# A change to a kernel

A Trainium2 kernel in raw Bass. Each change is traced through the code before it is run; then its result is given, and at the end why.

## The inputs

The reference program's inputs, by name, type and shape:

~~~text
L0_attn_hidden_states: float32 [4, 512, 512]
L0_attn_q_weight: float32 [512, 512]
L0_attn_q_scale: float32 [512]
L0_attn_k_weight: float32 [128, 512]
L0_attn_k_scale: float32 [128]
L0_attn_v_weight: float32 [128, 512]
L0_attn_v_scale: float32 [128]
L0_attn_o_weight: float32 [512, 512]
L0_attn_o_scale: float32 [512]
L0_ffn_w1: float32 [1792, 512]
L0_ffn_mean_w1: float32 [1792, 512]
L0_ffn_w2: float32 [512, 1792]
L0_ffn_mean_w2: float32 [512, 1792]
L0_ffn_w3: float32 [1792, 512]
L0_ffn_mean_w3: float32 [1792, 512]
~~~

## The kernel

This version passes the check below. Parts that the changes do not touch are left out, as marked.

~~~python
import numpy as np
import concourse.bass as bass
from concourse import mybir
from contextlib import ExitStack
FP32 = mybir.dt.float32
FP32R = mybir.dt.float32r
BF16 = mybir.dt.bfloat16
I32 = mybir.dt.int32
I8 = mybir.dt.int8
ALU = mybir.AluOpType
ACT = mybir.ActivationFunctionType
AX = mybir.AxisListType
P = 128
BATCH, SEQ, HID = 4, 512, 512
HEADS, KV_HEADS = 32, 8
HEAD_DIM = HID // HEADS
REP = HEADS // KV_HEADS
GROUPS = BATCH * KV_HEADS
INTER = 1792
KT = HID // P
TT = SEQ // P
NT = BATCH * TT
IT = INTER // P
QT, KTILE, VTILE, OT = 0, 4, 5, 6
WTILES = 10
BIT_IN = 768
EPS = 1e-5
FLT_MAX = float(np.finfo(np.float32).max)
GUARD = 1e6
SHIFT_MAX = 3e38
STACK = 96
SHIFT_ROW = 64
def positive(eng, sem, value):
    if not isinstance(value, int) or value > 0:
        eng.wait_ge(sem, value)
def settle(eng):
    eng.nop(nofuse=True)
Y_RING = 4
RING = 4
class Chain:
    def __init__(self, eng, sem):
        self.eng, self.sem, self.base, self.k, self.saved = eng, sem, 0, 0, 0
    def link(self, ins):
        ins.then_inc(self.sem, 1)
        self.k += 1
        self.eng.wait_ge(self.sem, self.base + self.k)
    def enter(self, i, per):
        self.saved, self.per = self.base + self.k, per
        self.base, self.k = self.saved + i * per, 0
    def leave(self, times):
        assert self.k == self.per, (self.k, self.per)
        self.base, self.k = self.saved + times * self.per, 0
def decoder_layer(nc, x, q_w, q_s, k_w, k_s, v_w, v_s, o_w, o_s, w1, m1, w2, m2, w3, m3, out):
    ctx = ExitStack()
    def sem(name):
        return ctx.enter_context(nc.semaphore(name))
    def sems(name, n):
        return [sem(f"{name}{i}") for i in range(n)]
    def region(scope):
        return lambda name, shape, dt=FP32: scope.enter_context(nc.sbuf_tensor(name, shape, dt))
    q_dram = nc.dram_tensor("q_parts", [GROUPS, 2, HEAD_DIM, REP, SEQ], FP32, kind="Internal").ap()
    k_dram = nc.dram_tensor("k_stack", [GROUPS, 4 * HEAD_DIM, SEQ], FP32, kind="Internal").ap()
    fac_dram = nc.dram_tensor("factors", [2, WTILES, P], FP32, kind="Internal").ap()
    u_dram = nc.dram_tensor("weighted_values", [BATCH, KT, 2 * REP, 2 * HEAD_DIM, SEQ], FP32, kind="Internal").ap()
    rec_dram = nc.dram_tensor("reciprocals", [BATCH, HEADS, SEQ], FP32, kind="Internal").ap()
    x1_dram = nc.dram_tensor("residual", [NT, P, HID], FP32, kind="Internal").ap()
# ... lines 67 to 79 left out
    wn, mn = stage[0::2], stage[1::2]
    v_sb = mid("v_sb", [P, GROUPS, TT, HEAD_DIM])
    with ExitStack() as scope:
        sb = region(scope)
        x_sb = sb("x_sb", [P, NT, HID])
        w_sgn = sb("w_sgn", [P, WTILES, HID], BF16)
        w_nat = sb("w_nat", [P, WTILES, HID])
        signs = sb("signs_qkv", [P, KT, BIT_IN], FP32R)
        scl = sb("scl", [P, WTILES])
        wstat = sb("wstat", [P, 6, WTILES])
        stats = sb("stats", [P, NT, 6])
        mv = sb("mv", [P, NT, 2])
# ... lines 92 to 101 left out
    with ExitStack() as scope:
        sb = region(scope)
        q_slot = [sb(f"q_slot{s}", [STACK, REP, SEQ], FP32R) for s in range(4)]
        k_slot = [sb(f"k_slot{s}", [STACK, SEQ], FP32R) for s in range(4)]
        v_slot = [sb(f"v_slot{s}", [P, TT, 32]) for s in range(2)]
        nmx = [sb(f"nmx{s}", [P, REP * TT]) for s in range(2)]
        shift = [sb(f"shift{s}", [REP * TT, 2, P], FP32R) for s in range(2)]
# ... lines 109 to 142 left out
    psum = ctx.enter_context(nc.psum_tensor("psum", [P, 8, 512], FP32))
    BANK = [psum[:, i, :] for i in range(8)]
# ... lines 145 to 149 left out
    sgn_ok = sem("sgn_ok")
    sgnT_ok = sem("sgnT_ok")
    signs_ok = sem("signs_ok")
    fac_out = sem("fac_out")
    fac_in = sem("fac_in")
    stat_ch = sem("stat_ch")
    rstd_ok = sem("rstd_ok")
    dve_ch = sem("dve_ch")
    xn_ok = sems("xn_ok", 2)
    xT_ok = sems("xT_ok", 2)
    xh_ok = sems("xh_ok", 2)
    xl_ok = sems("xl_ok", 2)
    q_mm = sem("q_mm")
    yq_ok = sem("yq_ok")
# ... lines 164 to 172 left out
    cleared = sem("cleared")
    slot_init = sem("slot_init")
    vs_ok = sem("vs_ok")
    s_mm = sem("s_mm")
# ... lines 177 to 230 left out
    WEIGHT_SETS = ((QT, 4), (KTILE, 2), (OT, 4))
    LAST_G = GROUPS - 1
    GATE, UP, DOWN = 0, 1, 2
    NORM_STEP = KT + TT
    LAG = 4
    MT = KTILE + 2
    CREDIT = 4
    S_AHEAD = 14
    S_USES = GROUPS * 8
    SUMS_STEP = (0, 3)
    ATTENDED_STEP = (2, 0)
    SPLIT_STEP = (2, 1)
    MEANS_STEP = (2, 1)
    PROJECT_STEPS = [(2, 2), (2, 3), (3, 0), (3, 1)]
    NORM_TILES = (1, 2)
    MEAN_BANK = 0
    def att_bank(b, n):
        return n if isinstance(b, int) else 6 + n % 2
    def norm_bank(b, n):
        return (6, 7, 6, 7)[n] if isinstance(b, int) else (6, 7, GATE, UP)[n]
    block = ctx.enter_context(nc.Block())
    def load_group(eng, g, s, done):
        for copy in range(2):
            eng.dma_start(q_slot[s][32 * copy:32 * copy + 32].bitcast(FP32),
                         q_dram[bass.ds(g, 1)].rearrange("o l d j t -> (o l d) j t")
                         ).then_inc(done, 16)
        eng.dma_start(k_slot[s][0:SHIFT_ROW].bitcast(FP32),
                     k_dram[bass.ds(g, 1)].rearrange("o r t -> (o r) t")).then_inc(done, 16)
    @block.sync
    def _(sp):
# ... lines 261 to 274 left out
        with sp.Fori(0, 2) as i:
            for p in range(2):
                b = 2 * i + p
                for m in range(5):
                    for part, (src, ready) in enumerate(((q_hi, qh_ok), (q_lo, ql_ok))):
                        sp.wait_ge(ready, (0, CREDIT)[part] + 5 * b + m + 1)
                        if m < 4:
# ... lines 282 to 286 left out
                        else:
                            for copy in range(2):
                                r = (2 * part + copy) * HEAD_DIM
                                dst = k_dram[bass.ds(8 * b, 8), r:r + HEAD_DIM, :]
                                sp.dma_start(dst, src[:, m, :].bitcast(FP32)).then_inc(part_out[m], 16)
        def load_shift(g, s):
            for part, ready in enumerate((sh_hi, sh_lo)):
                sp.wait_ge(ready, g + 1)
                sp.dma_start(q_slot[s][SHIFT_ROW + part:SHIFT_ROW + part + 1].bitcast(FP32).rearrange("o j (t c) -> o (j t) c", c=P),
                             shift[s % 2][:, part, :].bitcast(FP32)).then_inc(shift_in[s], 16)
        def store_values(g, s):
            sp.wait_ge(u_ok, g + 1)
            sp.dma_start(u_dram.rearrange("b k r c t -> (b k r c) t")[bass.ds(P * g, P)], u_sb[s % 2][:]
                         ).then_inc(u_out[s % 2], 16)
        sp.wait_ge(v_ok, BATCH)
        for m in range(5):
            sp.wait_ge(part_out[m], (BATCH + 1) * 64)
        sp.wait_ge(slot_init, 14)
        load_shift(0, 0)
        def load_tile(e, dst, sources, done):
            for k in range(2):
                sp.dma_start(dst[:, k, :], sources[k][bass.ds(e * P, P), :]).then_inc(done, 16)
            sp.dma_start(dst[:, 2, :].rearrange("p (t c) -> p t c", c=P),
                         sources[2][:, bass.ds(e * P, P)].rearrange("(t p) c -> p t c", p=P)).then_inc(done, 16)
        def load_sums(b):
            settle(sp)
            for k in range(KT):
                sp.dma_start(sums[2 * REP * TT * k:2 * REP * TT * (k + 1)],
                             u_dram[bass.ds(b, 1), k, :, HEAD_DIM, :].rearrange("o r (q t) -> (o r) q t", q=TT)
                             ).then_inc(sums_in, 16)
        def load_batch(b):
            sp.dma_start(x1[:], x[bass.ds(b, 1)].rearrange("o (t p) c -> (o p) t c", p=P)).then_inc(x_again, 16)
            for kt in range(KT):
                sp.dma_start(an[:, kt, :], u_dram[bass.ds(b, 1), kt].rearrange("o r c t -> (o r) c t")[:, 0:HEAD_DIM, :]
                             ).then_inc(an_in, 16)
        def load_reciprocals(b):
            sp.wait_ge(rec_ok, b + 1)
            settle(sp)
            sp.dma_start(rec_dram[bass.ds(b, 1)].rearrange("o h (q t) -> (o h q) t", q=TT), sums[:]).then_inc(rec_out, 16)
            sp.wait_ge(rec_out, 16 * (b + 1))
            settle(sp)
            for kt in range(KT):
                heads = rec_dram[bass.ds(b, 1), 2 * REP * kt:2 * REP * (kt + 1), :].rearrange("o h t -> (o h) t")
                sp.dma_start(al[:, kt, :].bitcast(FP32), heads.unsqueeze(1).to_broadcast([2 * REP, HEAD_DIM, SEQ])
                             ).then_inc(an_in, 16)
        def sp_steps(i, first=False, last=False):
            for s in range(4):
                g = 4 * i + s
                if s % 2 == 0 and not last:
                    h = s // 2
                    if not first:
                        sp.wait_ge(fsum_ok, 3 * (2 * i + h - 1))
                        sp.wait_ge(fsgn_ok, 3 * (2 * i + h - 1))
                        settle(sp)
                    load_tile(2 * i + h, wn[h], (w1, w3, w2), fw_in[h])
                    load_tile(2 * i + h, mn[h], (m1, m3, m2), fw_in[h])
                if not (last and s > 0):
                    positive(sp, t_mm, 16 * g)
                    load_group(sp, g + 3, (s + 3) % 4, slot_in[(s + 3) % 4])
                if not (last and s == 3):
                    load_shift(g + 1, (s + 1) % 4)
                if last and s == 0:
                    for p in range(2):
                        sp.wait_ge(u_out[p], 16 * KV_HEADS // 2)
                    load_sums(0)
                    load_batch(0)
                if last and s == 1:
                    load_reciprocals(0)
                if last and s >= 2:
                    if s == 2:
                        sp.wait_ge(fsum_ok, 3 * IT)
                        sp.wait_ge(fsgn_ok, 3 * IT)
                    for e in range(2 * (s - 2), 2 * (s - 1)):
                        load_tile(e, stage[e], (m1, m3, m2), m_in[e])
                if not (first and s == 0):
                    store_values(g - 1, s + 3)
        sp_steps(0, first=True)
        with sp.Fori(1, GROUPS // 4 - 1) as i:
            sp_steps(i)
        sp_steps(GROUPS // 4 - 1, last=True)
        store_values(LAST_G, 3)
        def store_residual(b):
            sp.wait_ge(x1_ok, 4 * (b + 1))
            settle(sp)
            sp.dma_start(x1_dram[bass.ds(4 * b, 4)].rearrange("t p c -> p t c"), x1[:]).then_inc(x1_out, 16)
        for e in range(RING, IT):
            sp.wait_ge(wT_mm, 3 * (e - RING + 1))
            load_tile(e, stage[e % RING], (m1, m3, m2), m_in[e % RING])
        store_residual(0)
        for p in range(2):
            sp.wait_ge(u_out[p], 16 * GROUPS // 2)
        def finish_batch(b):
            settle(sp)
            sp.wait_ge(x1_out, 16 * (b + 1))
            settle(sp)
            sp.dma_start(res[:], x1_dram[bass.ds(4 * b, TT)].rearrange("t p c -> p t c")).then_inc(res_in, 16)
            for t in range(TT):
                sp.wait_ge(res_ok, CREDIT + 4 * b + t + 1)
                settle(sp)
                sp.dma_start(out[bass.ds(b, 1), t * P:(t + 1) * P, :].rearrange("o p c -> (o p) c"),
                             res[:, t, :]).then_inc(out_done, 16)
        sp.wait_ge(wT_mm, 3 * IT)
        with sp.Fori(0, BATCH - 1) as b:
            load_sums(b + 1)
            sp.wait_ge(x2T_mm, 4 * (b + 1))
            settle(sp)
            sp.wait_ge(x1_out, 16 * (b + 1))
            settle(sp)
            sp.wait_ge(xn2_ok, 4 * (b + 1))
            settle(sp)
            sp.wait_ge(o_mm, 4 * (b + 1))
            settle(sp)
            load_batch(b + 1)
            load_reciprocals(b + 1)
            store_residual(b + 1)
            finish_batch(b)
            sp.wait_ge(out_done, 64 * (b + 1))
            settle(sp)
        finish_batch(BATCH - 1)
        sp.wait_ge(out_done, 64 * BATCH)
    @block.gpsimd
    def _(pool):
        nc.gpsimd.memset(ident[:], 0.0).then_inc(const_ok, 1)
        pool.wait_ge(const_ok, 1)
        nc.gpsimd.affine_select(out=ident[:], in_=ident[:], compare_op=ALU.not_equal, fill=1.0, base=0,
                                pattern=[[-1, P]], channel_multiplier=1).then_inc(const_ok, 1)
        pool.wait_ge(const_ok, 2)
        nc.gpsimd.tensor_copy(ident16[:], ident[:]).then_inc(const_ok, 1)
        nc.gpsimd.memset(half[:], -0.5).then_inc(const_ok, 1)
        nc.gpsimd.memset(ones[:], 1.0).then_inc(const_ok, 1)
        pool.wait_ge(const_ok, 5)
        pool.wait_ge(stat_ch, 2 * NT + 1)
        nc.gpsimd.tensor_tensor(rstd[:], ve[:], half[:], ALU.pow).then_inc(rstd_ok, 1)
        for p in range(2):
            pool.wait_ge(xn_ok[p], 8)
        for s in range(4):
            nc.gpsimd.memset(q_slot[s][SHIFT_ROW:STACK].bitcast(FP32), 0.0).then_inc(slot_init, 1)
        for m in range(5):
            pool.wait_ge(part_out[m], 2 * 64)
        for g in range(3):
            load_group(nc.gpsimd, g, g, first_in[g])
        def clear_shift(g, s):
            settle(pool)
            nc.gpsimd.memset(q_slot[s][SHIFT_ROW:SHIFT_ROW + 2].bitcast(FP32), 0.0).then_inc(cleared, 1)
        def fill_values(g, s):
            settle(pool)
            nc.gpsimd.tensor_copy(v_slot[s][:, :, 0:HEAD_DIM],
                                  v_sb[:, bass.ds(g, 1), :, :].rearrange("p o t d -> p (o t) d")).then_inc(vs_ok, 1)
        pool.wait_ge(slot_init, 14)
        pool.wait_ge(v_ok, BATCH)
        fill_values(0, 0)
        fill_values(1, 1)
        def pool_steps(i, first=False, last=False):
            for s in range(4):
                g = 4 * i + s
                if s % 2 == 1 and not last:
                    h = s // 2
                    pool.wait_ge(vs_ok, g + 1)
                    settle(pool)
                    pool.wait_ge(fw_in[h], 96 * (i + 1))
                    nc.gpsimd.tensor_tensor(wn[h][:], wn[h][:], mn[h][:], ALU.subtract).then_inc(fd_ok, 1)
                    pool.wait_ge(fd_ok, 2 * i + h + 1)
                if not (first and s == 0):
                    if not (last and s > 0):
                        pool.wait_ge(t_mm, 16 * g)
                        pool.wait_ge(vs_ok, g + 1)
                        clear_shift(g + 3, (s + 3) % 4)
                    if not (last and s == 3):
                        pool.wait_ge(pv_mm, 4 * g)
                        if not (last and s > 0):
                            pool.wait_ge(cleared, g)
                        fill_values(g + 1, (s + 1) % 2)
        pool_steps(0, first=True)
        with pool.Fori(1, GROUPS // 4 - 1) as i:
            pool_steps(i)
        pool_steps(GROUPS // 4 - 1, last=True)
        def norm_factor(b):
            pool.wait_ge(ve2_ok, b + 1)
            nc.gpsimd.tensor_tensor(rstd2[:], ve2[:], half[:, 0:TT], ALU.pow).then_inc(rstd2_ok, 1)
        norm_factor(0)
        def split_down(b, e, src, parity):
            n = IT * b + e
            pool.wait_ge(d_mm, CREDIT + n - 1)
            settle(pool)
            nc.gpsimd.tensor_copy(dh[parity][:], w2T[:, bass.ds(src, 1), :].rearrange("p o c -> p (o c)")
                                  ).then_inc(dh_ok, 1)
        pool.wait_ge(wT_ok, 3 * IT)
        with pool.Fori(0, BATCH - 1) as b:
            for e in range(LAG + NORM_STEP + 1):
                split_down(b, e, e, e % 2)
            norm_factor(b + 1)
            for e in range(LAG + NORM_STEP + 1, IT):
                split_down(b, e, e, e % 2)
        with pool.Fori(0, IT // 2) as i:
            for p in range(2):
                split_down(BATCH - 1, 2 * i + p, 2 * i + p, p)
    @block.scalar
    def _(act):
        act.nop(nofuse=True).then_inc(silu_ok, CREDIT)
        act.nop(nofuse=True).then_inc(yq_ok, CREDIT)
        def load_weight(src, t0, tiles, done):
            act.dma_start(w_nat[:, t0:t0 + tiles, :], src.rearrange("(t p) c -> p t c", p=P)).then_inc(done, 16)
        load_weight(q_w, QT, 4, w_in[0])
        load_weight(k_w, KTILE, 1, w_in[1])
        load_weight(v_w, VTILE, 1, w_in[1])
        load_weight(o_w, OT, 4, w_in[2])
        for src, t0, tiles in ((q_s, QT, 4), (k_s, KTILE, 1), (v_s, VTILE, 1), (o_s, OT, 4)):
            act.dma_start(scl[:, t0:t0 + tiles], src.rearrange("(t p) -> p t", p=P),
                          allow_slow_non_contiguous=True).then_inc(scl_in, 16)
        for n, (t0, tiles) in enumerate(WEIGHT_SETS):
            act.wait_ge(wstat_ok, n + 1)
            for m in range(t0, t0 + tiles):
                nc.scalar.activation(w_sgn[:, m, :], w_nat[:, m, :], ACT.Sign,
                                     scale=wstat[:, 2, m:m + 1]).then_inc(sgn_ok, 1)
            for m in range(t0, t0 + tiles):
                act.wait_ge(sgnT_ok, m + 1)
                dst = signs[:, :, m * P:(m + 1) * P] if m < OT else signs_o[:, :, (m - OT) * P:(m - OT + 1) * P]
                src = BANK[m % 4].bitcast(BF16)[:, 0:HID].rearrange("p (t c) -> p t c", c=P)
                nc.scalar.activation(dst, src, ACT.Copy).then_inc(signs_ok, 1)
        act.wait_ge(wstat_ok, 5)
        def scale_tile(b, m, slot):
            n = MT * b + m
            act.wait_ge(q_mm, n + 1)
            act.wait_ge(yg_ok, CREDIT + n + 1 - Y_RING)
            nc.scalar.activation(yq[slot], BANK[4 + m % 3], ACT.Copy, scale=wstat[:, 3, m:m + 1]).then_inc(yq_ok, 1)
        def hi_tile(b, m):
            act.wait_ge(yg_ok, CREDIT + MT * b + m + 1)
            act.wait_ge(part_out[m], 64 * (b + 1))
            nc.scalar.activation(q_hi[:, m, :], g_alt[m % 2][:], ACT.Copy).then_inc(qh_ok, 1)
        def values_out(b):
            act.wait_ge(vT_mm, CREDIT + b + 1)
            nc.scalar.activation(v_sb[:, bass.ds(KV_HEADS * b, KV_HEADS), :, :],
                                 BANK[7].rearrange("p (t h d) -> p h t d", t=TT, d=HEAD_DIM), ACT.Copy).then_inc(v_ok, 1)
        with act.Fori(0, 2) as i:
            for p in range(2):
# ... lines 522 to 534 left out
        def hi_attended(b, kt):
            act.wait_ge(aT_ok, 4 * b + kt + 1)
            positive(act, o_mm, 4 * b)
            nc.scalar.activation(ah[:, kt, :], an[:, kt, :], ACT.Copy).then_inc(ah_ok, 1)
        def hi_norm(b, kt):
            act.wait_ge(x2T_mm, 4 * b + kt + 1)
            positive(act, u_mm, IT * b)
            nc.scalar.activation(fxh[:, kt, :], BANK[norm_bank(b, kt)], ACT.Copy).then_inc(fxh_ok, 1)
        def act_steps(i, first=False, last=False):
            base = 4 * i
            for s in range(4):
                g = base + s
                for kt in range(TT):
                    for j in range(REP):
                        act.wait_ge(t_mm, 16 * g + 4 * kt + j + 1)
                        if j == 0:
                            positive(act, pv_mm, 4 * g + kt - 3)
                        nc.scalar.activation(probs[kt][:, j, :], BANK[4 + j % 2], ACT.Exp,
                                             scale=HEAD_DIM ** -0.5).then_inc(exp_ok, 1)
                        if kt == 0 and j == REP - 1 and not (first and s == 0):
                            reused = None if first and s < 3 else 4 * 2 * base + 16 * ((s - 3) // 2 + 1)
                            copy_u(g - 1, s - 1, reused)
                    if last and (s, kt) == SPLIT_STEP:
                        for k in range(KT):
                            hi_attended(0, k)
                    if s % 2 == 1 and kt > 0 and not last:
                        e = 2 * i + s // 2
                        act.wait_ge(fd_ok, e + 1)
                        nc.scalar.activation(sgn[:, bass.ds(e, 1), kt - 1, :].rearrange("p o c -> p (o c)"),
                                             wn[s // 2][:, kt - 1, :], ACT.Sign).then_inc(fsgn_ok, 1)
        def copy_u(g, s, reused):
            act.wait_ge(pv_mm, 4 * g + 4)
            if reused is not None:
                act.wait_ge(u_out[s % 2], reused)
            nc.scalar.activation(u_sb[s % 2][:], BANK[6], ACT.Copy).then_inc(u_ok, 1)
        act_steps(0, first=True)
        with act.Fori(1, GROUPS // 4 - 1) as i:
            act_steps(i)
        act_steps(GROUPS // 4 - 1, last=True)
        copy_u(LAST_G, 3, 16 * (GROUPS // 2 - 1))
        def weights_out(e):
            for k, dst in enumerate((w1T, w3T, w2T)):
                act.wait_ge(wT_mm, 3 * e + k + 1)
                nc.scalar.activation(dst[:, e, :], BANK[3 * (e % 2) + k], ACT.Copy).then_inc(wT_ok, 1)
        for p in range(2):
            act.wait_ge(u_out[p], 16 * GROUPS // 2)
        for e in range(IT - 1):
            weights_out(e)
            if e + 1 in NORM_TILES:
                n = 2 * NORM_TILES.index(e + 1)
                hi_norm(0, n)
                hi_norm(0, n + 1)
        weights_out(IT - 1)
        def hi_gate_up(n, src, parity):
            if n is not None:
                act.wait_ge(u_mm, n - 1)
            for k, w in enumerate((w1T, w3T)):
                nc.scalar.activation(wh[parity][:, k, :], w[:, bass.ds(src, 1), :].rearrange("p o c -> p (o c)"),
                                     ACT.Copy).then_inc(wh_ok, 1)
        def act_tile(b, e, nxt, p):
            n = IT * b + e
            act.wait_ge(g_mm, n + 1)
            act.wait_ge(hl_ok, CREDIT + n)
            nc.scalar.activation(gate[:], BANK[GATE], ACT.Silu).then_inc(silu_ok, 1)
            act.wait_ge(h_ok, CREDIT + n + 1)
            act.wait_ge(d_mm, CREDIT + n - 1)
            nc.scalar.activation(hh[p][:], gate[:], ACT.Copy).then_inc(hh_ok, 1)
            if nxt is not None:
                hi_gate_up(n + 2, nxt, p)
        act.wait_ge(wT_ok, 3 * IT)
        for p in range(2):
            hi_gate_up(None, p, p)
        with act.Fori(0, BATCH - 1) as b:
            for e in range(IT):
                act_tile(b, e, (e + 2) % IT, e % 2)
                if LAG <= e < LAG + KT:
                    hi_attended(b + 1, e - LAG)
            for kt in range(KT):
                hi_norm(b + 1, kt)
        with act.Fori(0, IT // 2 - 1) as i:
            for p in range(2):
                act_tile(BATCH - 1, 2 * i + p, 2 * i + p + 2, p)
        for e in range(IT - 2, IT):
            act_tile(BATCH - 1, e, None, e % 2)
    @block.vector
    def _(dve):
        dve.nop(nofuse=True).then_inc(h_ok, CREDIT)
        dve.nop(nofuse=True).then_inc(yg_ok, CREDIT)
        dve.nop(nofuse=True).then_inc(ql_ok, CREDIT)
        dve.nop(nofuse=True).then_inc(xl_ok[0], CREDIT)
        dve.nop(nofuse=True).then_inc(xl_ok[1], CREDIT)
        dve.nop(nofuse=True).then_inc(hl_ok, CREDIT)
        dve.nop(nofuse=True).then_inc(res_ok, CREDIT)
        v = nc.vector
        chain = Chain(dve, dve_ch)
        def token_stats(b):
            dve.wait_ge(x_in[b], 16)
            for t in range(TT * b, TT * (b + 1)):
                v.bn_stats(stats[:, t, :], x_sb[:, t, :]).then_inc(stat_ch, 1)
        for n, (t0, tiles) in enumerate(WEIGHT_SETS):
            token_stats(n)
            c = slice(t0, t0 + tiles)
            dve.wait_ge(w_in[n], (16, 32, 16)[n])
            chain.link(v.tensor_reduce(wstat[:, 0, c], w_nat[:, c, :], AX.X, ALU.add, apply_absolute_value=True))
            chain.link(v.tensor_scalar(wstat[:, 1, c], wstat[:, 0, c], 1.0 / HID, 1e-8, ALU.mult, ALU.max))
            v.reciprocal(wstat[:, 2, c], wstat[:, 1, c]).then_inc(wstat_ok, 1)
        token_stats(BATCH - 1)
        dve.wait_ge(stat_ch, NT)
        for t in range(NT):
            v.bn_aggr(mv[:, t, :], stats[:, t, :]).then_inc(stat_ch, 1)
        dve.wait_ge(stat_ch, 2 * NT)
        v.tensor_scalar(ve[:], mv[:, :, 1], EPS, None, ALU.add).then_inc(stat_ch, 1)
        dve.wait_ge(scl_in, 64)
        chain.link(v.tensor_tensor(wstat[:, 5, :], wstat[:, 1, :], scl[:], ALU.mult))
        v.tensor_scalar(wstat[:, 3, :], wstat[:, 5, :], -FLT_MAX, FLT_MAX, ALU.max, ALU.min).then_inc(wstat_ok, 1)
        chain.link(v.tensor_scalar(wstat[:, 0, :], wstat[:, 5, :], 0.0, 0.0, ALU.mult, ALU.is_equal))
        v.tensor_scalar(wstat[:, 4, :], wstat[:, 0, :], -1.0, 1.0, ALU.mult, ALU.add).then_inc(wstat_ok, 1)
        dve.wait_ge(sgnT_ok, WTILES)
        for s in range(4):
            v.memset(k_slot[s][SHIFT_ROW:STACK].bitcast(FP32), 0.0).then_inc(slot_init, 1)
        for s in range(2):
            v.memset(v_slot[s][:, :, HEAD_DIM:], 1.0).then_inc(slot_init, 1)
        dve.wait_ge(slot_init, 6)
        for s in range(4):
            v.memset(k_slot[s][SHIFT_ROW:SHIFT_ROW + 2].bitcast(FP32), 1.0).then_inc(slot_init, 1)
        dve.wait_ge(wstat_ok, 5)
        dve.wait_ge(rstd_ok, 1)
        def norm(i, p):
            for t in range(TT):
                tile = 4 * (2 * i + p) + t
                dve.wait_ge(xT_ok[p], CREDIT + 4 * i)
                v.tensor_scalar(xn[p][:, t, :], x_sb[:, bass.ds(tile, 1), :].rearrange("p o c -> p (o c)"),
                                mv[:, bass.ds(tile, 1), 0:1].rearrange("p o c -> p (o c)"),
                                rstd[:, bass.ds(tile, 1)], ALU.subtract, ALU.mult).then_inc(xn_ok[p], 1)
        def guard(b, m, slot):
            y, alt, mask = yq[slot], g_alt[m % 2][:], g_mask[m % 2][:]
            dve.wait_ge(yq_ok, CREDIT + MT * b + m + 1)
            if m == 1:
                dve.wait_ge(vT_mm, CREDIT + b)
            else:
                dve.wait_ge(ql_ok, CREDIT + 5 * b + max(m - 1, 0))
            v.tensor_scalar(alt, y, GUARD, -GUARD, ALU.min, ALU.max)
            v.tensor_scalar(mask, y, wstat[:, 4, m:m + 1], 0.0, ALU.mult, ALU.is_equal).then_inc(mask_ok, 1)
            if m > 0:
                lo_tile(b, m - 1)
            dve.wait_ge(mask_ok, MT * b + m + 1)
            settle(dve)
            v.copy_predicated(alt, mask, y).then_inc(yg_ok, 1)
        def lo_tile(b, m):
            dve.wait_ge(qh_ok, 5 * b + m + 1)
            v.tensor_tensor(q_lo[:, m, :], g_alt[m % 2][:], q_hi[:, m, :].bitcast(FP32), ALU.subtract).then_inc(ql_ok, 1)
        with dve.Fori(0, 2) as i:
            for p in range(2):
                norm(i, p)
            for p in range(2):
                for kt in range(KT):
                    dve.wait_ge(xh_ok[p], 4 * i + kt + 1)
                    v.tensor_tensor(xl[p][:, kt, :], BANK[kt], xh[p][:, kt, :].bitcast(FP32),
                                    ALU.subtract).then_inc(xl_ok[p], 1)
            for p in range(2):
                for m in range(MT):
                    guard(2 * i + p, m, (MT * p + m) % Y_RING)
        def maxima(base, nn):
            rel, j, half_tile = nn // 8, nn % 8 // 2, nn % 2
            c = j * TT + 2 * half_tile
            dve.wait_ge(s_mm, 8 * base + nn + 1)
            pair = psum[:, 2 * half_tile:2 * half_tile + 2, :]
            v.tensor_reduce(nmx[rel % 2][:, c:c + 2], pair, AX.X, ALU.max, negate=True).then_inc(s_max, 1)
        def split_shift(g, s, reused):
            dve.wait_ge(mT_ok, g + 1)
            if reused is not None:
                dve.wait_ge(shift_in[(s + 2) % 4], reused)
            src = BANK[7][0:REP * TT, 0:P]
            v.tensor_scalar(shift[s % 2][:, 0, :], src, -SHIFT_MAX, SHIFT_MAX, ALU.max, ALU.min).then_inc(sh_hi, 1)
            dve.wait_ge(sh_hi, g + 1)
            v.scalar_tensor_tensor(shift[s % 2][:, 1, :], src, -SHIFT_MAX, shift[s % 2][:, 0, :].bitcast(FP32),
                                   ALU.max, ALU.subtract).then_inc(sh_lo, 1)
        def invert_sums(b):
            dve.wait_ge(sums_in, 64 * (b + 1))
            v.reciprocal(sums[:], sums[:]).then_inc(rec_ok, 1)
        def attended(b, kt):
            if kt == 0:
                dve.wait_ge(an_in, 128 * (b + 1))
            v.tensor_tensor(an[:, kt, :], an[:, kt, :], al[:, kt, :].bitcast(FP32), ALU.mult).then_inc(aT_ok, 1)
        def lo_attended(b, kt):
            dve.wait_ge(ah_ok, 4 * b + kt + 1)
            v.tensor_tensor(al[:, kt, :], an[:, kt, :], ah[:, kt, :].bitcast(FP32), ALU.subtract).then_inc(al_ok, 1)
        def lo_norm(b, kt):
            dve.wait_ge(fxh_ok, 4 * b + kt + 1)
            v.tensor_tensor(fxl[:, kt, :], BANK[norm_bank(b, kt)], fxh[:, kt, :].bitcast(FP32), ALU.subtract
                            ).then_inc(fxl_ok, 1)
        def residual(b, t, chain):
            row = [fac_row[:, a, :, :].rearrange("p t c -> p (t c)") for a in range(2)]
            y = oy[:]
            dve.wait_ge(o_mm, 4 * b + t + 1)
            v.tensor_tensor(y, BANK[att_bank(b, t)], row[0], ALU.mult).then_inc(oy_ok, 1)
            dve.wait_ge(oy_ok, 4 * b + t + 1)
            chain.link(v.tensor_tensor(o_alt[:], y, y, ALU.is_equal))
            chain.link(v.scalar_tensor_tensor(o_alt[:], o_alt[:], GUARD, y, ALU.mult, ALU.min))
            v.tensor_scalar(o_alt[:], o_alt[:], -GUARD, None, ALU.max)
            chain.link(v.scalar_tensor_tensor(o_mask[:], y, 0.0, row[1], ALU.mult, ALU.is_equal))
            settle(dve)
            chain.link(v.copy_predicated(o_alt[:], o_mask[:], y))
            if t == 0:
                dve.wait_ge(x_again, 16 * (b + 1))
            v.tensor_tensor(x1[:, t, :], x1[:, t, :], o_alt[:], ALU.add).then_inc(x1_ok, 1)
            dve.wait_ge(x1_ok, 4 * b + t + 1)
            chain.link(v.bn_stats(st2[:, t, :], x1[:, t, :]))
        def second_norm(b, chain):
            settle(dve)
            for t in range(TT):
                last = v.bn_aggr(mv2[:, t, :], st2[:, t, :])
            chain.link(last)
            v.tensor_scalar(ve2[:], mv2[:, :, 1], EPS, None, ALU.add).then_inc(ve2_ok, 1)
            dve.wait_ge(rstd2_ok, b + 1)
            dve.wait_ge(al_ok, 4 * (b + 1))
            for t in range(TT):
                v.tensor_scalar(an[:, t, :], x1[:, t, :], mv2[:, t, 0:1], rstd2[:, t:t + 1],
                                ALU.subtract, ALU.mult).then_inc(xn2_ok, 1)
        per_batch = TT * 5 + 1
        c_chain = Chain(dve, c_ch)
        def weight_means():
            dve.wait_ge(fac_in, 16)
            dve.wait_ge(fsum_ok, 3 * IT)
            v.tensor_reduce(dtot[:], dsum[:], AX.X, ALU.add).then_inc(dtot_ok, 1)
            dve.wait_ge(ctot_mm, 1)
            v.tensor_scalar(coeff[:], BANK[MEAN_BANK][:, 0:3], 1.0 / (INTER * HID), None, ALU.mult).then_inc(coeff_ok, 1)
# ... lines 762 to 793 left out
            if nn == 8:
                split_shift(0, 0, None)
        dve_steps(0, first=True)
        with dve.Fori(1, GROUPS // 4 - 1) as i:
            dve_steps(i)
        dve_steps(GROUPS // 4 - 1, last=True)
        second_norm(0, c_chain)
        dve.wait_ge(coeff_ok, 1)
        dve.wait_ge(fsgn_ok, 3 * IT)
        for e in range(IT):
            slot = e % RING
            dve.wait_ge(m_in[slot], 48 * (e // RING + 1))
            for k in range(3):
                v.scalar_tensor_tensor(stage[slot][:, k, :], sgn[:, e, k, :], coeff[:, k:k + 1], stage[slot][:, k, :],
                                       ALU.mult, ALU.add).then_inc(w_ok, 1)
            if e in NORM_TILES:
                n = 2 * NORM_TILES.index(e)
                lo_norm(0, n)
                lo_norm(0, n + 1)
        def lo_gate_up(done, src, parity):
            for k, w in enumerate((w1T, w3T)):
                dve.wait_ge(wh_ok, done + k + 1)
                v.tensor_tensor(wl[parity][:, k, :], w[:, bass.ds(src, 1), :].rearrange("p o c -> p (o c)"),
                                wh[parity][:, k, :].bitcast(FP32), ALU.subtract).then_inc(wl_ok, 1)
        def dve_tile(b, e, src, nxt, p):
            n = IT * b + e
            dve.wait_ge(silu_ok, CREDIT + n + 1)
            dve.wait_ge(u_mm, n + 1)
            v.tensor_tensor(gate[:], gate[:], BANK[UP], ALU.mult).then_inc(h_ok, 1)
            dve.wait_ge(hh_ok, n + 1)
            v.tensor_tensor(hl[p][:], gate[:], hh[p][:].bitcast(FP32), ALU.subtract).then_inc(hl_ok, 1)
            dve.wait_ge(dh_ok, n + 1)
            v.tensor_tensor(dl[p][:], w2T[:, bass.ds(src, 1), :].rearrange("p o c -> p (o c)"),
                            dh[p][:].bitcast(FP32), ALU.subtract).then_inc(dl_ok, 1)
            if nxt is not None:
                lo_gate_up(2 * (n + 2), nxt, p)
        def results(b):
            dve.wait_ge(d_mm, CREDIT + IT * (b + 1))
            dve.wait_ge(res_in, 16 * (b + 1))
            for t in range(TT):
                v.tensor_tensor(res[:, t, :], BANK[DOWN + t], res[:, t, :], ALU.add).then_inc(res_ok, 1)
        for p in range(2):
            lo_gate_up(2 * p, p, p)
        with dve.Fori(0, BATCH - 1) as b:
            c_chain.enter(b, per_batch)
            for e in range(IT):
                dve_tile(b, e, e, (e + 2) % IT, e % 2)
                if e == 0:
                    invert_sums(b + 1)
                if LAG <= e < LAG + KT:
                    lo_attended(b + 1, e - LAG)
                if LAG <= e + 1 < LAG + KT:
                    attended(b + 1, e + 1 - LAG)
                if LAG + KT <= e < LAG + KT + TT:
                    residual(b + 1, e - LAG - KT, c_chain)
                elif e == LAG + NORM_STEP:
                    second_norm(b + 1, c_chain)
            for kt in range(KT):
                lo_norm(b + 1, kt)
            results(b)
            c_chain.leave(BATCH - 1)
        with dve.Fori(0, IT // 2 - 1) as i:
            for p in range(2):
                dve_tile(BATCH - 1, 2 * i + p, 2 * i + p, 2 * i + p + 2, p)
        for e in range(IT - 2, IT):
            dve_tile(BATCH - 1, e, e, None, e % 2)
        results(BATCH - 1)
    @block.tensor
    def _(pe):
        pe.nop(nofuse=True).then_inc(d_mm, CREDIT)
        pe.nop(nofuse=True).then_inc(vT_mm, CREDIT)
        pe.nop(nofuse=True).then_inc(xT_ok[0], CREDIT)
        pe.nop(nofuse=True).then_inc(xT_ok[1], CREDIT)
        mm, tr = nc.tensor.matmul, nc.tensor.transpose
        pe.wait_ge(const_ok, 5)
        for m in range(WTILES):
            pe.wait_ge(sgn_ok, m + 1)
            positive(pe, signs_ok, m - 3)
            for kt in range(KT):
                last = tr(BANK[m % 4].bitcast(BF16)[:, kt * P:(kt + 1) * P], w_sgn[:, m, kt * P:(kt + 1) * P], ident16[:])
            last.then_inc(sgnT_ok, 1)
        pe.wait_ge(signs_ok, WTILES)
        def transpose_values_in(b):
            pe.wait_ge(yg_ok, CREDIT + MT * (b + 1))
            for t in range(TT):
                last = tr(BANK[7][:, t * P:(t + 1) * P], g_alt[1][:, t * P:(t + 1) * P], ident[:])
            last.then_inc(vT_mm, 1)
        with pe.Fori(0, 2) as i:
            for p in range(2):
                pe.wait_ge(xn_ok[p], 4 * (i + 1))
                pe.wait_ge(xl_ok[1 - p], CREDIT + 4 * (i + p))
                for kt in range(KT):
                    for t in range(TT):
                        last = tr(BANK[kt][:, t * P:(t + 1) * P], xn[p][:, t, kt * P:(kt + 1) * P], ident[:])
                    last.then_inc(xT_ok[p], 1)
            for p in range(2):
                b = 2 * i + p
                pe.wait_ge(xl_ok[p], CREDIT + 4 * (i + 1))
                for m in range(MT):
                    pe.wait_ge(yq_ok, CREDIT + MT * b + m - 2)
                    w = slice(m * P, (m + 1) * P)
                    for kt in range(KT):
                        mm(BANK[4 + m % 3], signs[:, kt, w], xh[p][:, kt, :], start=(kt == 0), stop=False)
                        last = mm(BANK[4 + m % 3], signs[:, kt, w], xl[p][:, kt, :], start=False, stop=(kt == KT - 1))
                    last.then_inc(q_mm, 1)
                    if p == 1 and m == 1:
                        transpose_values_in(b - 1)
            pe.wait_ge(v_ok, 2 * i + 1)
            transpose_values_in(2 * i + 1)
        pe.wait_ge(v_ok, BATCH)
        pe.wait_ge(slot_init, 14)
        def scores(i, nn, tiles=(0, 1)):
            rel, j, half_tile = nn // 8, nn % 8 // 2, nn % 2
            s = rel % 4
            if nn % 8 == 0 and tiles[0] == 0:
                if isinstance(i, int) and 4 * i + rel < 3:
                    pe.wait_ge(first_in[s], 48)
                else:
                    pe.wait_ge(slot_in[s], 48 * (i + rel // 4 + 1))
                positive(pe, cleared, 4 * i + rel - 3)
            if tiles[0] == 0:
                positive(pe, s_max, 32 * i + nn - 1)
            for a in tiles:
                q = 2 * half_tile + a
                last = mm(BANK[q], q_slot[s][:, j, q * P:(q + 1) * P], k_slot[s][:], start=True, stop=True)
            if tiles[-1] == 1:
                last.then_inc(s_mm, 1)
        def transpose_maxima(g, s):
            pe.wait_ge(s_max, 8 * g + 8)
            positive(pe, sh_lo, g)
            tr(BANK[7][0:REP * TT, 0:P], nmx[s % 2][:], ident[:]).then_inc(mT_ok, 1)
        def shifted_scores(i, s, kt, j):
            g = 4 * i + s
            if kt == 0 and j == 0:
                pe.wait_ge(shift_in[s], 32 * (i + 1))
            positive(pe, exp_ok, 16 * g + 4 * kt + j - 1)
            mm(BANK[4 + j % 2], k_slot[s][:, kt * P:(kt + 1) * P], q_slot[s][:, j, :],
               start=True, stop=True).then_inc(t_mm, 1)
        def weigh_values(g, s, kt):
            pe.wait_ge(exp_ok, 16 * g + 4 * kt + 4)
            if kt == 0:
                pe.wait_ge(vs_ok, g + 1)
                positive(pe, u_ok, g)
            for j in range(REP):
                last = mm(psum[32 * j:32 * j + 32, 6, :], v_slot[s % 2][:, kt, :], probs[kt][:, j, :],
                          start=(kt == 0), stop=(kt == TT - 1))
            last.then_inc(pv_mm, 1)
        def project(b, t):
            if t == 0:
                pe.wait_ge(al_ok, 4 * (b + 1))
                positive(pe, fxl_ok, 4 * b)
            if t >= 2 and not isinstance(b, int):
                pe.wait_ge(oy_ok, 4 * b + t - 1)
            for kt in range(KT):
                mm(BANK[att_bank(b, t)], ah[:, kt, t * P:(t + 1) * P], signs_o[:, kt, :], start=(kt == 0), stop=False)
                last = mm(BANK[att_bank(b, t)], al[:, kt, t * P:(t + 1) * P], signs_o[:, kt, :],
                          start=False, stop=(kt == KT - 1))
            last.then_inc(o_mm, 1)
        def transpose_norm(b, kt):
            if kt == 0:
                pe.wait_ge(xn2_ok, 4 * (b + 1))
                pe.wait_ge(oy_ok, 4 * (b + 1))
            if kt >= 2:
                if isinstance(b, int):
                    pe.wait_ge(fxl_ok, kt - 1)
                else:
                    pe.wait_ge((silu_ok, h_ok)[kt - 2], CREDIT + IT * b)
            for t in range(TT):
                last = tr(BANK[norm_bank(b, kt)][:, t * P:(t + 1) * P], an[:, t, kt * P:(kt + 1) * P], ident[:])
            last.then_inc(x2T_mm, 1)
        def pe_steps(i, first=False, last=False):
            for s in range(4):
                g = 4 * i + s
                for kt in range(TT):
                    nn = 8 * s + 2 * kt + S_AHEAD
                    further = not (last and nn >= 32)
                    shifted_scores(i, s, kt, 0)
                    if further:
                        scores(i, nn, (0,))
                    shifted_scores(i, s, kt, 1)
                    if further:
                        scores(i, nn, (1,))
                        scores(i, nn + 1, (0,))
# ... lines 977 to 1018 left out
        def three(o, lhs_hi, lhs_lo, rhs_hi, rhs_lo, first, final):
            mm(o, lhs_hi, rhs_hi, start=first, stop=False)
            mm(o, lhs_hi, rhs_lo, start=False, stop=False)
            return mm(o, lhs_lo, rhs_hi, start=False, stop=final)
        def gate_up(n, p, start=None):
            for k, (bank, used, done) in enumerate(((GATE, silu_ok, g_mm), (UP, h_ok, u_mm))):
                pe.wait_ge(wl_ok, 2 * n + k + 1)
                pe.wait_ge(used, CREDIT + n)
                for kt in range(KT):
                    c = slice(kt * P, (kt + 1) * P)
                    last = three(BANK[bank], wh[p][:, k, c], wl[p][:, k, c], fxh[:, kt, :], fxl[:, kt, :],
                                 kt == 0, kt == KT - 1)
                last.then_inc(done, 1)
        def down(n, p, first, final):
            pe.wait_ge(dl_ok, n + 1)
            pe.wait_ge(hl_ok, CREDIT + n + 1)
            for t in range(TT):
                c = slice(t * P, (t + 1) * P)
                last = three(BANK[DOWN + t], hh[p][:, c], hl[p][:, c], dh[p][:], dl[p][:], first, final)
            last.then_inc(d_mm, 1)
# ... lines 1039 to 1063 left out
_INS = ["L0_attn_hidden_states", "L0_attn_q_weight", "L0_attn_q_scale", "L0_attn_k_weight", "L0_attn_k_scale",
        "L0_attn_v_weight", "L0_attn_v_scale", "L0_attn_o_weight", "L0_attn_o_scale",
        "L0_ffn_w1", "L0_ffn_mean_w1", "L0_ffn_w2", "L0_ffn_mean_w2", "L0_ffn_w3", "L0_ffn_mean_w3"]
_OUTS = [((BATCH, SEQ, HID), "float32")]
def kernel(**inputs):
# ... lines 1069 to 1074 left out
    for name in _INS:
        a = _np.ascontiguousarray(inputs[name])
        arrays[f"in_{name}_dram"] = a
        args.append(nc.dram_tensor(f"in_{name}_dram", a.shape, _mybir.dt.from_np(a.dtype), kind="ExternalInput").ap())
    for i, (shape, dtype) in enumerate(_OUTS):
        dt = _mybir.dt.from_np(_np.dtype(dtype))
        args.append(nc.dram_tensor(f"out_{i}_dram", shape, dt, kind="ExternalOutput").ap())
# ... lines 1082 to 1085 left out
~~~

## The check

Each version is built for the chip and then run in the instruction-level simulator with its race detector on. The run must end, and the outputs must be finite and agree with the reference within bounds. A version can fail by a data race, a semaphore race, a deadlock, NaN or inf, wrong values, a read of memory that it has not written, or a refusal by the build. The simulator fills memory that was never written with NaN and refuses most reads of bytes that still belong to an earlier tile. The race detector takes semaphore waits and drains, with what follows from them, as order. Queue order serves between TensorE's matmuls and transposes, except in the row-tile case below; on another engine it does not order a compute instruction's write after an earlier compute instruction's read, whatever the distance. It also counts as data races, when nothing orders them, two engines on one PSUM bank and 32-partition quadrant, reads included; two matmuls from different row tiles of one tiling mode into one bank and quadrant; and two Pool instructions in which different Q7 cores both read or both write the same 16 partitions, the cores being counted from each operand's start partition. A wait on an engine's compute instruction covers its earlier compute instructions. Most reads of SBUF or PSUM bytes last written under another tensor's name are refused, padding included.

## Change 1, to the kernel above

~~~diff
--- before.py
+++ after.py
@@ -417,6 +417,17 @@
         pool.wait_ge(const_ok, 5)
         pool.wait_ge(stat_ch, 2 * NT + 1)
         nc.gpsimd.tensor_tensor(rstd[:], ve[:], half[:], ALU.pow).then_inc(rstd_ok, 1)
+        pool.wait_ge(sgnT_ok, WTILES)
+        pool.wait_ge(rstd_ok, 1)
+        for s in range(4):
+            nc.gpsimd.memset(k_slot[s][SHIFT_ROW:STACK].bitcast(FP32), 0.0).then_inc(slot_init, 1)
+        pool.wait_ge(slot_init, 4)
+        for s in range(2):
+            nc.gpsimd.memset(v_slot[s][:, :, HEAD_DIM:], 1.0).then_inc(slot_init, 1)
+        pool.wait_ge(slot_init, 6)
+        for s in range(4):
+            nc.gpsimd.memset(k_slot[s][SHIFT_ROW:SHIFT_ROW + 2].bitcast(FP32), 1.0).then_inc(slot_init, 1)
+        pool.wait_ge(slot_init, 10)
         for p in range(2):
             pool.wait_ge(xn_ok[p], 8)
         for s in range(4):
@@ -631,32 +642,30 @@
             dve.wait_ge(x_in[b], 16)
             for t in range(TT * b, TT * (b + 1)):
                 v.bn_stats(stats[:, t, :], x_sb[:, t, :]).then_inc(stat_ch, 1)
-        for n, (t0, tiles) in enumerate(WEIGHT_SETS):
-            token_stats(n)
+        def weight_scales(n):
+            t0, tiles = WEIGHT_SETS[n]
             c = slice(t0, t0 + tiles)
             dve.wait_ge(w_in[n], (16, 32, 16)[n])
             chain.link(v.tensor_reduce(wstat[:, 0, c], w_nat[:, c, :], AX.X, ALU.add, apply_absolute_value=True))
             chain.link(v.tensor_scalar(wstat[:, 1, c], wstat[:, 0, c], 1.0 / HID, 1e-8, ALU.mult, ALU.max))
             v.reciprocal(wstat[:, 2, c], wstat[:, 1, c]).then_inc(wstat_ok, 1)
-        token_stats(BATCH - 1)
+        token_stats(0)
+        weight_scales(0)
+        token_stats(1)
+        weight_scales(1)
+        token_stats(2)
+        token_stats(3)
         dve.wait_ge(stat_ch, NT)
         for t in range(NT):
             v.bn_aggr(mv[:, t, :], stats[:, t, :]).then_inc(stat_ch, 1)
         dve.wait_ge(stat_ch, 2 * NT)
         v.tensor_scalar(ve[:], mv[:, :, 1], EPS, None, ALU.add).then_inc(stat_ch, 1)
+        weight_scales(2)
         dve.wait_ge(scl_in, 64)
         chain.link(v.tensor_tensor(wstat[:, 5, :], wstat[:, 1, :], scl[:], ALU.mult))
         v.tensor_scalar(wstat[:, 3, :], wstat[:, 5, :], -FLT_MAX, FLT_MAX, ALU.max, ALU.min).then_inc(wstat_ok, 1)
         chain.link(v.tensor_scalar(wstat[:, 0, :], wstat[:, 5, :], 0.0, 0.0, ALU.mult, ALU.is_equal))
         v.tensor_scalar(wstat[:, 4, :], wstat[:, 0, :], -1.0, 1.0, ALU.mult, ALU.add).then_inc(wstat_ok, 1)
-        dve.wait_ge(sgnT_ok, WTILES)
-        for s in range(4):
-            v.memset(k_slot[s][SHIFT_ROW:STACK].bitcast(FP32), 0.0).then_inc(slot_init, 1)
-        for s in range(2):
-            v.memset(v_slot[s][:, :, HEAD_DIM:], 1.0).then_inc(slot_init, 1)
-        dve.wait_ge(slot_init, 6)
-        for s in range(4):
-            v.memset(k_slot[s][SHIFT_ROW:SHIFT_ROW + 2].bitcast(FP32), 1.0).then_inc(slot_init, 1)
         dve.wait_ge(wstat_ok, 5)
         dve.wait_ge(rstd_ok, 1)
         def norm(i, p):
@@ -881,8 +890,8 @@
         with pe.Fori(0, 2) as i:
             for p in range(2):
                 pe.wait_ge(xn_ok[p], 4 * (i + 1))
-                pe.wait_ge(xl_ok[1 - p], CREDIT + 4 * (i + p))
                 for kt in range(KT):
+                    pe.wait_ge(xl_ok[1 - p], CREDIT + 4 * (i + p - 1) + kt + 1)
                     for t in range(TT):
                         last = tr(BANK[kt][:, t * P:(t + 1) * P], xn[p][:, t, kt * P:(kt + 1) * P], ident[:])
                     last.then_inc(xT_ok[p], 1)
~~~

### Trace

1. The diff, hunk by hunk.
 - Hunk 1 (Pool): waits on `sgnT_ok` and `rstd_ok`, then ten memsets. Four cover `k_slot[s][64:96]`, two cover `v_slot[s][:, :, 16:]`, four cover `k_slot[s][64:66]`. Waits on `slot_init` at 4, 6 and 10.
 - Hunk 2 (Vector): the weight loop becomes `weight_scales(n)`, with set 2 moved behind the write of `ve`. The ten memsets, the `sgnT_ok` wait and the `slot_init` 6 wait leave.
 - Hunk 3 (TensorE): one `xl_ok[1 - p]` wait per `p` becomes one per `kt`, guarding `BANK[0..3]`.

2. Which old bytes lie under the new memsets? Offsets counted from the start of the scope: `x_sb` is 16*512*4 = 32768 B, `w_sgn` 10*512*2 = 10240 B (to 43008), and `w_nat` 20480 B follows. In the later scope four `q_slot` of 8192 B fill 32768 B. Four `k_slot` of 2048 B reach 40960, and two `v_slot` of 512 B reach 41984. If both scopes start at one base, the memsets fall wholly on `w_sgn`. Its last readers are the PE transposes, and `last.then_inc(sgnT_ok, 1)` follows each tile's group. `pool.wait_ge(sgnT_ok, WTILES)` therefore covers all ten tiles. The ACT writes of `w_sgn` precede through `sgn_ok`, and DVE's reads of `w_nat` precede through `wstat_ok`. The overwrite is ordered.

3. Do the Pool memsets collide between Q7 cores? The Trainium skill's GPSIMD page warns that consecutive Pool instructions are no barrier between cores. By the check's count, a memset from partition 64 has core 0 on 64..79, while `rstd` and `v_slot` from partition 0 have core 4 there. Neighbour by neighbour:
 - `rstd` pow, then k memsets: `pool.wait_ge(rstd_ok, 1)` stands between.
 - k memsets, then v memsets: `pool.wait_ge(slot_init, 4)`.
 - v memsets, then the ones rows: `pool.wait_ge(slot_init, 6)`, which also orders the 64..65 ones after the 64..95 zeros.
 - ones rows, then the `q_slot` memsets: `pool.wait_ge(slot_init, 10)`, and both start at 64.
 - the `q_slot` memsets, then `fill_values` from partition 0: `pool.wait_ge(slot_init, 14)`, printed and kept.
 Each change of start partition has a completion wait.

4. Is `slot_init` still unambiguous? Increments are 4 + 2 + 4 + 4 = 14, all now from Pool. Wait 4 can be met only by the first four, 6 by the next two, 10 by the next four. SP, PE and Pool still wait for 14, which is the total, so those waits are both reachable and complete.

5. Are the memsets legal? Pool memsets of rows 64..95 of an FP32R tile bitcast to FP32 and of rows 64..65 match the forms used for `q_slot`. The `v_slot` one is a [128, 4, 16] fp32 pattern in SBUF, with the partition in dim 0. No PSUM is touched.

6. Who still needs the removed DVE waits? After them came `norm`, writing `xn`. DVE may now write `xn` while PE still transposes signs. The declaration of `xn` is left out; it falls among omitted lines, so its address is not asserted. `xn` is used together with `x_sb`, `w_sgn` and `mv`, and nothing printed places it on `w_sgn`. The DVE subtraction into `xl` reads `BANK[kt]` only after `xh_ok`, which follows the PE transposes into that bank, and those follow `signs_ok` at 10. DVE's later use of `nmx` and `shift`, which do lie on old `w_sgn`/`w_nat` bytes, comes after `s_mm`, which PE raises after `slot_init` 14 and its earlier sign transposes. Nothing printed depended on the removed waits alone.

7. Do other engines still see initialised slots? PE reads `k_slot` and `v_slot` after `pe.wait_ge(slot_init, 14)`. `load_group` for groups 0..2 writes rows 0..63 of `k_slot` from Pool's own queue, behind `sgnT_ok`. SP's loads come after its own wait for 14. `fill_values` writes columns 0..15 and the memset 16..31, so all 32 columns carry the new name.

8. Does moving set 2 break `wstat`? The sequence is `wstat_ok` 1 (set 0), 2 (set 1), 3 (set 2), then 4 and 5, so ACT's `n + 1` and 5 mean what they did. `wstat[:, 5, :]` reads all ten columns of `wstat[:, 1, :]`; set 2's columns 6..9 are finished by `chain.link`, which waits on `dve_ch`. The later write of `wstat[:, 0, :]` comes behind the linked readers. `chain.k` is counted per link, so order is irrelevant to its targets. `stat_ch` is 16 after four `token_stats`, 32 after `bn_aggr`, 33 after `ve`: Pool's `2 * NT + 1` holds.

9. Can a cycle form? Pool waits for `sgnT_ok` 10, which needs `wstat_ok` 3, which needs `w_in[2]` and `stat_ch` from DVE itself. DVE then waits for `rstd_ok`, raised by Pool before its new waits. `xn_ok` 8 on each `p` comes from `norm`, which needs `xT_ok` from PE, and PE does not wait for `slot_init` until after that loop. No edge returns to Pool.

10. Are the new `xl_ok` targets right? The formula is 4 + 4*(i + p - 1) + kt + 1.
 - i=0, p=0: 1..4 on `xl_ok[1]`, met by the credit nop of 4; no earlier reader exists except ACT's sign copies, closed by `signs_ok` 10.
 - i=0, p=1: 5..8 on `xl_ok[0]`, the four subtractions of batch 0.
 - i=1, p=0: 5..8 on `xl_ok[1]`, batch 1.
 - i=1, p=1: 9..12 on `xl_ok[0]`, batch 2.
 Each target names exactly the subtraction that read the same `BANK[kt]`. The increments come from DVE alone, in order. At kt = 3 the target equals the old one.

11. Is ACT's read of the bank also covered? `dve.wait_ge(xh_ok[p], 4 * i + kt + 1)` precedes each subtraction. ACT's lines are left out, but the DVE line subtracts `xh` from the same bank, so `xh_ok` stands for the finished ACT copy. PE then writes `BANK[0]` while DVE may read `BANK[1]`: different banks, which the Trainium skill's PSUM page says run clean. DVE's subtractions need the previous `p`'s transposes, ACT's copies behind `xh_ok` and both norms, and no transpose behind PE's own wait, so PE's stepwise wait cannot block them.

12. At i=0, p=0 the intermediate `i + p - 1` is -1, though the final value is 1 to 4. The Trainium skill does not say how a builder handles this; the finished value is positive, and that leaves a small residual risk.

13. Weighing: no step reached a fault. The riskiest new access is the Pool memset of `k_slot` over `w_sgn`, closed by `pool.wait_ge(sgnT_ok, WTILES)`; next are the changes of Pool start partition, closed by the waits on `rstd_ok` and `slot_init`. The remaining doubt is the unseen placement of `xn` and the negative intermediate. The forecast is a pass.

Verdict before the run: it passes the check (chance of passing: 87 in 100).

### Result

The version passed the check.

## Why change 1 passed

A near version failed with a data race:

~~~text
RaceCondition: Serialization hazard (Pool instruction with Q7 core 0 writing SBUF partitions 64-79 then Pool instruction with Q7 core 4 writing SBUF partitions 64-79): the earlier instruction is Pool instruction #15 and engine Pool is only synchronized with Pool instructions through #11 when the current instruction issues; two Q7 cores both reading, or both writing, the same 16 SBUF partitions at the same time can corrupt data and hang the Pool engine (seen on trn2 hardware). Make the Pool engine wait for the earlier instruction's completion before it issues the current one.
Earlier instruction:
[cut]
~~~

From that version to this one:

~~~diff
--- before.py
+++ after.py
@@ -422,4 +422,5 @@
         for s in range(4):
             nc.gpsimd.memset(k_slot[s][SHIFT_ROW:STACK].bitcast(FP32), 0.0).then_inc(slot_init, 1)
+        pool.wait_ge(slot_init, 4)
         for s in range(2):
             nc.gpsimd.memset(v_slot[s][:, :, HEAD_DIM:], 1.0).then_inc(slot_init, 1)
~~~

The easiest break was in the ten memsets that hunk 1 puts on Pool. `k_slot[s][SHIFT_ROW:STACK]` starts at partition 64, so core 0 writes 64-79. `v_slot[s][:, :, HEAD_DIM:]` starts at 0, so core 4 writes 64-79. The bytes are in different tensors, yet two cores write the same 16 partitions.

The deciding rule comes from the message and the check: Pool must wait for the earlier instruction's completion before it issues such a second one. The GPSIMD page of the Trainium skill supports it, saying that consecutive Pool instructions are no barrier between cores.

`pool.wait_ge(slot_init, 4)` is met only when all four k memsets are complete. The near version differs by that line alone and reports core 0, then core 4, on 64-79. Likely the earlier one, #15, is the last k memset: synchronization through #11 fits the `rstd_ok` wait, with four memsets after it. The message as printed does not name the tensors.

`slot_init` at 6 and 10 guard the later memset groups, and the `rstd_ok` wait separates the pow. Before the change these ten memsets ran on Vector, so no Q7 core took part. `pool.wait_ge(sgnT_ok, WTILES)` moves with them and keeps the sign transposes ahead of the overwrite. A chip run: not run.

The trace in hindsight. The forecast was right. Step 3 decided it: it lists every change of start partition around the moved memsets and names `pool.wait_ge(slot_init, 4)` between the k and v memsets, the line whose absence failed the near version. Step 4's sum holds, 4 + 2 + 4 + 4 = 14. Step 10's targets recount to 1..4, 5..8, 5..8 and 9..12. Step 6 rests partly on the omitted declaration of `xn`, and step 11 on omitted ACT lines behind `xh_ok`; step 2 supposes that both scopes start at one base. The pass settles for the simulator the doubt of step 12 about the intermediate -1, and shows no race from where `xn` lies.

To carry over. When memsets move from Vector to Pool, list the start partition of each neighbouring Pool operand and check for a completion wait wherever different Q7 cores would write the same 16 partitions, even in unrelated tensors.
